# A change to a kernel

A Trainium2 kernel in raw Bass. Each change is traced through the code before it is run; then its result is given, and at the end why.

## The inputs

From the reference program:

~~~python
kernel_name = 'mk_rec_standalone_d1_rec_r8_705aee'
_drawn_inputs = setup_inputs
def setup_inputs(seed: int=0):
    np.random.seed(seed)
    _w = jnp.asarray
    def _rec_inputs():
        import jax
        import jax.numpy as jnp
        _rk = jax.random.key(seed)
        r_input = jax.random.randint(jax.random.fold_in(_rk, 1), (512, 200), 23, 149997, jnp.int32)
        return r_input
    r_input = _rec_inputs()
    def _L0_rec_setup():
        import jax, jax.numpy as jnp
        import numpy as np
        NTOKEN = 18750
        NINP = 64
        NHID = 2 * NINP
        NEDGE = 300000
        B, L = (64, 200)
        def gcn_conv(x, W, b, src, dst, n):
            h = x @ W
            deg = jnp.zeros((n,), h.dtype).at[dst].add(1.0) + 1.0
            dinv = jax.lax.rsqrt(deg)
            norm = dinv[src] * dinv[dst]
            agg = jax.ops.segment_sum(h[src] * norm[:, None], dst, num_segments=n)
            return agg + h * (dinv * dinv)[:, None] + b
        key = jax.random.key(seed)
        ks = jax.random.split(key, 8)
        def xavier(k, shape):
            scale = (2.0 / (shape[0] + shape[1])) ** 0.5
            return scale * jax.random.normal(k, shape, jnp.float32)
        emb = xavier(ks[0], (NTOKEN, NINP)).at[0].set(0.0)
        W1 = xavier(ks[1], (NINP, NHID))
        b1 = jnp.zeros((NHID,), jnp.float32)
        W2 = xavier(ks[2], (NHID, NINP))
        b2 = jnp.zeros((NINP,), jnp.float32)
        edge_index = jax.random.randint(ks[3], (2, NEDGE), 0, NTOKEN, dtype=jnp.int32).astype(jnp.int64)
        inp = jax.random.randint(ks[4], (B, L), 0, NTOKEN, dtype=jnp.int32).astype(jnp.int64)
        input_timestamp = jax.random.randint(ks[5], (B, L), 0, 37500, dtype=jnp.int32).astype(jnp.int64)
        return {'emb': emb, 'W1': W1, 'b1': b1, 'W2': W2, 'b2': b2, 'input': inp, 'input_timestamp': input_timestamp, 'edge_index': edge_index}
    _L0_rec_all = _L0_rec_setup()
    _L0_rec_in = {k: v for k, v in _L0_rec_all.items() if k in ('emb', 'W1', 'b1', 'W2', 'b2', 'input_timestamp', 'edge_index')}
    del _L0_rec_all
    return {'r_input': r_input, 'L0_rec_emb': _L0_rec_in['emb'], 'L0_rec_W1': _L0_rec_in['W1'], 'L0_rec_b1': _L0_rec_in['b1'], 'L0_rec_W2': _L0_rec_in['W2'], 'L0_rec_b2': _L0_rec_in['b2'], 'L0_rec_input_timestamp': _L0_rec_in['input_timestamp'], 'L0_rec_edge_index': _L0_rec_in['edge_index']}
def setup_inputs(seed=0):
    import zlib
    import numpy as np
    out = dict(_drawn_inputs(seed))
    spreads = {'L0_rec_b1': (0.0, 0.1), 'L0_rec_b2': (0.0, 0.1)}
    factors = {'L0_rec_emb': 8.0, 'L0_rec_W1': 8.0}
    for name, (base, spread) in spreads.items():
        noise = np.random.default_rng([zlib.crc32(name.encode()), seed]).standard_normal(out[name].shape)
        drawn = base * np.exp(spread * noise) if base else spread * noise
        out[name] = jnp.asarray(drawn.astype(out[name].dtype))
    for name, factor in factors.items():
        out[name] = (out[name] * factor).astype(out[name].dtype)
    return out
~~~

## The kernel

This version passes the check below. Parts that the changes do not touch are left out, as marked.

~~~python
# ... lines 1 to 3 stand in the diff
ALU = mybir.AluOpType
ACT = mybir.ActivationFunctionType
AX = mybir.AxisListType
F32 = mybir.dt.float32
BF16 = mybir.dt.bfloat16
I32 = mybir.dt.int32
I16 = mybir.dt.int16
P = 128
NODES, F, HID, EDGES = 18750, 64, 128, 300000
BATCH, SEQ = 512, 200
REQS = BATCH * SEQ
RT = REQS // P
LAST = NODES - 1
OG = 10
# ... lines 18 to 24 stand in the diff
PADB = BB * NBATCH
FULLB = NODES // P
TAIL = NODES - FULLB * P
PARTS = 3
ROW = PARTS * F
ARENA = 260 * ROW
CHUNKS, SB = 5, 16
COLS = (1 << SB) // P
# ... lines 33 to 41 left out
HH = 8
TT = 4
HALVES = EC // HH
HU = 6
SUP, SPE, WIN = 3, 38, 3
CELLS = BLOCKS // WIN
ST = SPE * CELLS
ZB0 = SPE * SUP
ZB = BLOCKS - ZB0
ZT, ZLAST = 18, 10
DT = (ZB - 1) * ZT + ZLAST
OV, THIRD = 48, 17
OT = 3 * SPE
ZOFF = (SPE + 1) * 512 - ZB0 * P
HIGH = SPE + 1
BT = 4
NB = -(-ST // BT)
NPAIR = -(-NB // 2)
GT = -(-ST // P)
DZ, DO = GT * P, GT * P + ZT * ZB
RING = 18
OHRING = 6
UR = 4
FREE_FROM = 24
# ... lines 66 to 78 stand in the diff
            return ctx.enter_context(nc.sbuf_tensor(name, shape, dt))
        def sem(name):
            return ctx.enter_context(nc.semaphore(name))
# ... lines 82 to 84 left out
        acc = arena[:, PADB * ROW:PADB * ROW + 2 * PADB * F].bitcast(F32)
        acc3 = acc.rearrange("p (b f) -> p b f", f=F)
# ... lines 87 to 113 left out
        src_of, beyond, o_list = k_e[:, 0:P].bitcast(I32), k_e[:, P:2 * P], k_e[:, 2 * P:3 * P]
# ... lines 115 to 117 left out
        io_r = sb("io_r", [P, RT], I32)
# ... lines 119 to 127 left out
        zring = sb("zring", [P, RING, ROW], BF16)
        zoh = sb("zoh", [P, RING, P], BF16)
        ooh = sb("ooh", [P, OHRING, SUP * P], BF16)
        res = sb("res", [P, 2, BB * F], F32)
# ... lines 132 to 146 left out
        ahead = sb("ahead", [P, 2, GT + 1], F32)
        row_f = sb("row_f", [P, GT + 1], F32)
# ... lines 149 to 155 stand in the diff
        lead_h = sb("lead_h", [P, 2, ROWS], BF16)
        tmp = sb("tmp", [P, SUP, F], F32)
# ... lines 158 to 166 left out
        rowf = sb("rowf", [P, 1], F32)
# ... lines 168 to 178 left out
        b1r = sb("b1r", [HID, P], F32)
        b2r = sb("b2r", [P, F], F32)
        w12 = sb("w12", [P, P], F32)
        c12 = sb("c12", [P, F], F32)
        req = sb("req", [P, RT], I32)
        oidx = sb("oidx", [P, 2, ROUND], I32)
        reqkey = sb("reqkey", [P, RT], F32)
        top8 = sb("top8", [P, 8], F32)
# ... lines 187 to 201 stand in the diff
        xoh = diff[:, 0:P // 2].bitcast(BF16)
        xends = sb("xends", [1, 2], F32)
        xends_i = sb("xends_i", [1, 2], I32)
# ... lines 205 to 207 left out
        py = [psum[2:4], psum[4:6]]
# ... lines 209 to 220 left out
        step = sem("step")
# ... lines 222 to 264 left out
        evac = sem("evac")
# ... lines 266 to 268 left out
        gathered = [sem(f"gathered{u}") for u in range(RING)]
        zmm = sem("zmm")
        z_evac = sem("z_evac")
# ... lines 272 to 282 left out
        held = sem("held")
# ... lines 284 to 295 left out
        tab1_out = [sem(f"tab1_out{n}") for n in range(UR)]
        tab_in = [sem(f"tab_in{n}") for n in range(4)]
# ... lines 298 to 310 stand in the diff
        put = [sem(f"put{q}") for q in range(QG)]
        block = ctx.enter_context(nc.Block())
        OH_STEP = 2 * HU - HU // 3
        HFREE = 8
        FREE = 2
        PIECES = [(0, 37), (37, 74), (74, 110), (110, BLOCKS)]
# ... lines 317 to 321 left out
        def cut_last():
            what, stride, src, dst, before, wide, cut = steps[-1]
# ... lines 324 to 376 left out
        def open_batch(sl):
            return CELLS * sl // BT
        def close_batch(sl):
# ... lines 380 to 385 stand in the diff
                if layer or sl not in LATE:
# ... lines 387 to 389 left out
            if layer == 0:
                for sl in LATE:
# ... lines 392 to 399 stand in the diff
                while left and given + len(now) < goal and (left[0][2] or j >= wait_until):
                    now = now + [left.pop(0)]
                    kind, blk, n = now[-1]
# ... lines 403 to 408 left out
        PLAN, MINI = zip(*(planned(layer) for layer in range(2)))
        ITEMS = [[item for now in plan for item in now] for plan in PLAN]
        FIRST_ITEM = [[sum(len(now) for now in plan[:j]) for j in range(NB + 1)] for plan in PLAN]
        NI = len(ITEMS[0])
# ... lines 413 to 415 left out
        def units_of(layer):
# ... lines 417 to 419 left out
            return sorted(((b, n, min(at, NB)) for b, n, at in units), key=lambda unit: unit[2])
        UNITS = [units_of(layer) for layer in range(2)]
# ... lines 422 to 429 stand in the diff
            return layer * len(range(u, NI, RING))
# ... lines 431 to 439 left out
        PREPARED = prep_at(GT - 1) + 6
        LIST_AT = PREPARED + 3
# ... lines 442 to 453 left out
        def _(sp):
# ... lines 455 to 488 left out
            def unit_out(layer, u, b, n):
                if layer == 0:
                    sp.wait_ge(unit_lo, u + 1)
                    sp.dma_start(table1[b * P:(b + n) * P, :].rearrange("(b p) f -> p b f", p=P),
# ... lines 493 to 504 stand in the diff
                    sp.wait_ge(rel_out, 16 * (p * 2 * BT // P + 1))
                sp.dma_start(srow[:, p % 2, :],
                             srel[p * 2 * BT:(p + 1) * 2 * BT, :].rearrange("t e -> (t e)").rearrange("(a x) -> a x", a=1)
                             .to_broadcast([P, 2 * BT * P])).then_inc(srow_in[p % 2], 16)
            rel_store(0)
            for layer in range(2):
                lag = LAG if layer == 0 else 4
                for p in range(NPAIR):
                    for j in (2 * p - 7, 2 * p - 6):
# ... lines 514 to 519 left out
                        for unit in units_at(layer, j - lag):
# ... lines 521 to 526 stand in the diff
                if layer == 0:
                    for p in range(2):
                        sources_in(1, p)
                    for n in range(UR):
                        sp.wait_ge(tab1_out[n], 16 * TAB1[n])
                    sp.wait_ge(ymm, NB + FREE)
                    sp.wait_ge(redone, 1)
# ... lines 534 to 546 stand in the diff
            pool.iota(it_y[:, 0:1], pattern=[[1, 1]], base=0, channel_multiplier=1).then_inc(iotas, 1)
            pool.iota(iorep[:, :, :], pattern=[[1, BLOCKS], [0, TT]], base=0, channel_multiplier=0,
# ... lines 549 to 554 left out
            for k in range(7, SB):
                dst, bits, q = sgn_l[:, k - 7, :], SB - 7, k - 7
# ... lines 557 to 571 left out
            def cell_rows(g):
# ... lines 573 to 576 left out
                pool.indirect_dma_start(
                    out=cell_row[:, g % 2, :], out_offset=None, in_=flat,
                    in_offset=bass.IndirectOffsetOnAxis(ap=begin[:, g:g + 1], axis=0)).then_inc(cell_in[g % 2], 16)
# ... lines 580 to 583 left out
            pool.wait_ge(begin_ready, 2)
# ... lines 585 to 590 stand in the diff
                rows_of = (table, table1)[layer]
# ... lines 592 to 594 left out
                else:
                    for n in range(UR):
                        pool.wait_ge(tab1_out[n], 16 * TAB1[n])
                between = {}
                if layer == 0:
                    for g in range(1, GT):
# ... lines 601 to 606 stand in the diff
                        what(*((g, g + 1) if what is rank_rows else (g,)))
                    if kind != "z" and not listed:
                        pool.wait_ge(o_sources, 1)
                        listed = True
                    col = n * ZB + blk if kind == "z" else ZT * ZB + n * SPE + blk
                    pool.wait_ge(zmm, layer * NI + i + 1)
# ... lines 613 to 618 stand in the diff
                with pool.If(many >= 1):
                    pool.wait_ge(x_begin, layer + 1)
                    pool.dma_start(k_a.rearrange("p (q e) -> p q e", e=P), line.rearrange("(q p) e -> p q e", p=P)).then_inc(x_keys, 16)
                    with pool.Fori(0, ALL) as t:
                        pool.wait_ge(x_idx, t + (layer * ALL + 1))
                        pool.sem_inc(held, 1)
                        pool.indirect_dma_start(
                            out=zring[:, 0, :], out_offset=None, in_=rows_of,
                            in_offset=bass.IndirectOffsetOnAxis(ap=xsrc[:, 0:1], axis=0)).then_inc(x_got[layer], 16)
                    pool.wait_ge(x_sums, layer + 1)
                    if layer == 0:
                        for n in range(UR):
                            pool.wait_ge(tab1_out[n], 16 * TAB1[n])
                        for lo, up in PIECES:
                            pool.dma_start(table1[lo * P:up * P, :].rearrange("(b p) f -> p b f", p=P),
# ... lines 634 to 675 stand in the diff
        def _(act):
# ... lines 677 to 738 left out
            for layer in range(2):
                for j in range(NB + LAG):
                    if j < NB:
                        act.wait_ge(ymm, layer * NB + j - 1 + FREE)
                        for h in range(2):
                            act.wait_ge(gmm, 2 * layer * NB + 2 * j + h + 1)
                            act.activation(grow[:, j % 2, h * 2 * ROW:(h + 1) * 2 * ROW], pg[h][:, 0:2 * ROW],
                                           ACT.Copy).then_inc(evac, 1)
                    if layer == 0 and 1 <= j < RANKED:
                        rank(EARLY + (j - 1) // 2, (j - 1) % 2)
                    if layer == 0:
                        for u, b, n in units_at(0, j - 3):
                            act.wait_ge(unit_x, u + 1)
                            if u >= UR:
                                act.wait_ge(tab1_out[u % UR], 16 * (u // UR))
                            act.activation(xpart[:, u % UR, 0:n, 0, :], acc3[:, b:b + n, :], ACT.Copy).then_inc(unit_hi, 1)
                        for u, b, n in units_at(0, j - 5):
                            act.wait_ge(unit_res, u + 1)
                            act.activation(xpart[:, u % UR, 0:n, 1, :], b3(xres[:, u % UR, 0:n * F]), ACT.Copy).then_inc(unit_mid, 1)
# ... lines 758 to 764 stand in the diff
        def _(pe):
            visits = Count(pe, "pe_visits")
            pe.sem_inc(hist_mm, HFREE)
            pe.sem_inc(ymm, FREE)
            pe.sem_inc(zmm, RING)
# ... lines 770 to 775 left out
            def count_half(bank, h, n, steps=None):
                blk = halves[h][:, P * HH:(P + BLOCKS) * HH].rearrange("p (s j t) -> p s j t", s=HH // TT, t=TT)
# ... lines 778 to 868 left out
            for layer in range(2):
# ... lines 870 to 878 left out
                def gather(j, t, k):
                    w = (j * BT + t) % CELLS
                    e = (j % 2 * BT + t) * P
                    table_to(w * WIN + k)
                    mm = pe.matmul(pg[t // 2][:, t % 2 * ROW:(t % 2 + 1) * ROW], s_oh[:, j // 2 % 2, k, e:e + P],
                                   xtab[:, (w * WIN + k) * ROW:(w * WIN + k + 1) * ROW], start=(k == 0), stop=(k == WIN - 1))
                    if t % 2 and k == WIN - 1:
                        mm.then_inc(gmm, 1)
# ... lines 887 to 893 left out
                def rows_in(item):
                    i = place[item]
                    pe.wait_ge(gathered[i % RING], 16 * (i // RING + 1 + ring_used(layer, i % RING)))
                    return i % RING
                def z_tiles(j):
                    mini = []
                    for item in PLAN[layer][j]:
                        kind, blk, n = item
# ... lines 902 to 908 stand in the diff
                            u = rows_in(item)
                            pe.matmul(pz[:, 0:ROW], zoh[:, u, :], zring[:, u, :], start=False,
                                      stop=(n == (ZT if blk < ZB - 1 else ZLAST) - 1)).then_inc(zmm, 1)
# ... lines 912 to 934 left out
                def scatter(j, t, k):
                    c = j * BT + t
                    if c >= ST:
                        return
                    sl, w = c // CELLS, c % CELLS
                    if w == 0 and k == 0:
                        own_rows(sl)
                    mm = pe.matmul(sums(sl, k), dwin[:, j % 2, t, k * P:(k + 1) * P], grow[:, j % 2, t * ROW:(t + 1) * ROW],
                                   start=False, stop=(w == CELLS - 1 and k >= 1))
                    if k == SUP - 1 and (t == BT - 1 or c == ST - 1):
                        mm.then_inc(ymm, 1)
# ... lines 946 to 949 left out
                for j in range(NB):
                    pe.wait_ge(d_ready, layer * NB + j + 1)
                    if layer == 0:
# ... lines 953 to 955 left out
                        if j == LIST_AT + LIST_STEP * 17 + 2:
                            pe.wait_ge(o_ready, 1)
                            pe.wait_ge(lanes_ready, GT)
                            pe.transpose(pt[:, 0:OT], o_list[0:OT, :], ident[0:OT, 0:OT]).then_inc(o_tr, 1)
                        if j == LIST_AT + LIST_STEP * 17 + 6:
                            pe.wait_ge(bad_ready, 1)
# ... lines 962 to 974 stand in the diff
                with pe.If(many >= 1):
# ... lines 976 to 980 left out
                    with pe.Fori(0, ALL) as t:
# ... lines 982 to 984 left out
                        pe.sem_inc(held, 1)
# ... lines 986 to 998 left out
        def _(dve):
# ... lines 1000 to 1003 left out
            def note(ins):
                at[0] += 1
                ins.then_inc(step, 1)
            def link(ins):
                at[0] += 1
                ins.then_inc(step, 1)
                dve.wait_ge(step, at[0])
# ... lines 1011 to 1120 left out
            def requests(n):
                t0, t1 = (ccol[:, q, 0:RT] for q in range(2))
                if n == 0:
                    dve.wait_ge(req_in, 16)
                    link(dve.tensor_copy(t0.bitcast(F32), req[:, :]))
                    link(dve.tensor_scalar(t1.bitcast(F32), t0.bitcast(F32), 0.0, float(NODES), ALU.is_lt, ALU.mult))
# ... lines 1127 to 1139 stand in the diff
                    if n == RND0 + 3:
                        dve.wait_ge(count_tr, 1)
# ... lines 1142 to 1251 left out
            for h in range(2):
# ... lines 1253 to 1256 left out
                link(dve.tensor_scalar(z_at[:, at_z], got_z, 15, None, ALU.logical_shift_right))
            link(dve.tensor_scalar(sidx[:, 0:ZT * ZB], sidx[:, 0:ZT * ZB], float(NODES), None, ALU.min))
# ... lines 1259 to 1264 stand in the diff
                link(dve.tensor_scalar(inside[:, GT:GT + 1], rowf[:, :], float(ZB - 1), None, ALU.is_equal))
                link(dve.tensor_scalar(bad[0:ZB, GT + 1:GT + 2], z_rows[0:ZB, ZLAST * P - 1:ZLAST * P], end[0:ZB],
                                       inside[0:ZB, GT:GT + 1], ALU.is_lt, ALU.mult))
            def prepare(j):
                for name, g in prep_steps(j):
# ... lines 1270 to 1275 stand in the diff
                    link(dve.memset(o_rows, 0.0))
                    dve.sem_inc(o_clear, 1)
# ... lines 1278 to 1308 left out
            for layer in range(2):
# ... lines 1310 to 1324 left out
                def late_out(sl):
# ... lines 1326 to 1331 left out
                    dve.tensor_tensor(rows, rows, tmp[:, :, :], ALU.add).then_inc(mini_out, 1)
# ... lines 1333 to 1341 left out
                            late_out(MINI[layer][j])
                def units_step(j):
# ... lines 1344 to 1350 stand in the diff
                            dve.wait_ge(y_evac, layer * SPE + sl + 1)
                        add = c12 if layer == 0 else b2r
# ... lines 1353 to 1358 left out
                    for u, b, n in units_at(layer, j - 2):
                        dve.wait_ge(unit_sum, u + 1)
                        dve.tensor_tensor(acc3[:, b:b + n, :], acc3[:, b:b + n, :],
                                          dinv[:, b:b + n].unsqueeze(2).to_broadcast([P, n, F]), ALU.mult).then_inc(unit_x, 1)
# ... lines 1363 to 1391 left out
                for j in range(NB):
# ... lines 1393 to 1406 left out
                    if layer and j == NB - 1:
                        dve.wait_ge(d_ready, 2 * NB)
# ... lines 1409 to 1420 stand in the diff
                    units_step(j)
                if layer == 0:
# ... lines 1423 to 1426 left out
                    link(dve.tensor_scalar(nreq[:, 1:2], nrf[:, 7:8], 1.0, None, ALU.max))
                    link(dve.tensor_scalar(nmore[:, 0:MORE], io_r[0:1, 0:MORE], 8.0, float(DONE8), ALU.mult, ALU.add))
# ... lines 1429 to 1434 stand in the diff
                        chain.add()
                        dve.max(top8[:, :], reqkey[:, :]).then_inc(x_chain, 1)
                        dve.wait_ge(x_chain, chain.value())
                        chain.add()
                        dve.match_replace(reqkey[:, :], top8[:, :], reqkey[:, :], 0.0).then_inc(x_chain, 1)
                        dve.wait_ge(x_chain, chain.value())
                        chain.add()
                        dve.tensor_copy(comp[:, bass.ds(r * 8 + DONE8, 8)], top8[:, :]).then_inc(x_chain, 1)
                        dve.wait_ge(x_chain, chain.value())
                    many = dve.value_load(flag[0:1, 0:1], min_val=0, max_val=1)
                with dve.If(many >= 1):
# ... lines 1446 to 1454 left out
                    if layer == 0:
                        for n in range(UR):
                            dve.wait_ge(tab1_out[n], 16 * TAB1[n])
# ... lines 1458 to 1464 stand in the diff
                    for c in range(CHUNKS):
                        dve.wait_ge(x_turn, layer * CHUNKS + c + 1)
                        dve.sem_inc(held, 1)
                        key = k_a[:, c * COLS:(c + 1) * COLS].bitcast(I32)
                        to = k_b[:, c * COLS:(c + 1) * COLS]
                        t0, t1, t2, t3 = (half[:, q * COLS:(q + 1) * COLS].bitcast(I32) for q in range(4))
# ... lines 1471 to 1487 left out
                    with dve.Fori(0, ALL) as t:
# ... lines 1489 to 1502 left out
                        with dve.Fori(0, s + 1) as j:
# ... lines 1504 to 1506 left out
                            dve.tensor_scalar(xoh, colf[:, :], xblk[:, bass.ds(at_blk, 1)], xdsf[:, 0:1],
                                              ALU.add, ALU.is_equal).then_inc(x_oh, 1)
# ... lines 1509 to 1515 left out
                    if layer == 0:
                        then(dve.tensor_tensor(acc3, acc3, by_root, ALU.mult))
                        for a in range(PARTS):
                            then(dve.tensor_copy(xtab4[:, :, a, :], acc3))
                            if a < PARTS - 1:
# ... lines 1521 to 1529 stand in the diff
    import concourse.bacc as bacc
    from concourse.bass_utils import run_bass_kernel_spmd
    nc = bacc.Bacc("TRN2", target_bir_lowering=False, num_devices=1)
    arrays, args = {}, []
    for name in _INS:
        a = np.ascontiguousarray(inputs[name])
        arrays["in_" + name] = a
        args.append(nc.dram_tensor("in_" + name, a.shape, mybir.dt.from_np(a.dtype), kind="ExternalInput").ap())
# ... lines 1538 to 1541 left out
~~~

## The check

Each version is built for the chip and then run in the instruction-level simulator with its race detector on. The run must end, and the outputs must be finite and agree with the reference within bounds. A version can fail by a data race, a semaphore race, a deadlock, NaN or inf, wrong values, a read of memory that it has not written, or a refusal by the build. The simulator fills memory that was never written with NaN and refuses most reads of bytes that still belong to an earlier tile.

## Change 1, to the kernel above

~~~diff
--- before.py
+++ after.py
@@ -1,3 +1,4 @@
+import math
 from contextlib import ExitStack
 import concourse.bass as bass
 from concourse import mybir
@@ -18,7 +19,7 @@
 QG = 14
 ROUND = OG * QG
 RCOLS = -(-RT // ROUND) * ROUND
-FILL = 25
+FILL = 16
 BLOCKS = -(-NODES // P)
 BB = 8
 NBATCH = 19
@@ -66,13 +67,36 @@
 RND0, RND1 = 3, 23
 DONE8 = (RND1 - RND0) * 8
 MORE = (RT - DONE8) // 8
+SLOT = 4 * P
+NROWS = SPE * SLOT
+EG, SG = 6, 2
+EARLY_COLS = EG * OG
+PER_PART, TOO_LATE = 100, 1e-4
+def slot_of(z):
+    return z + z * 37 // 256
+EMPTY = [s for s in range(SPE) if s not in [slot_of(z) for z in range(ZB)]]
+LAST_AT = slot_of(ZB - 1) * SLOT + SUP * P + LAST % P
+def key_of(row):
+    bits = ((1 << 15) - 1 - row) << 10
+    return math.ldexp(1 + bits / (1 << 23), 1) if bits < 1 << 23 else math.ldexp(1 + (bits % (1 << 23)) / (1 << 23), 1 + (bits >> 23))
+def groups_with(column):
+    for groups in range(1, SPE):
+        mean = PER_PART * (groups * SLOT - sum(s < groups for s in EMPTY) * P) / NODES
+        term = total = math.exp(-mean)
+        for n in range(1, column + 1):
+            term *= mean / n
+            total += term
+        if total < TOO_LATE:
+            return groups
+    return SPE
+GROUPS = [groups_with((q + 1) * OG - 1) for q in range(EG)]
 def gcn_program(nc, r_input, emb, w1, b1, w2, b2, edges, out):
     table = nc.dram_tensor("table", (PADB * P, ROW), BF16, kind="Internal").ap()
     srel = nc.dram_tensor("srel", (GT * P, P), I16, kind="Internal").ap()
     line = nc.dram_tensor("line", (ALL, P), F32, kind="Internal").ap()
     over = nc.dram_tensor("over", (GT * P, OV), F32, kind="Internal").ap()
     table1 = nc.dram_tensor("table1", (BLOCKS * P, ROW), BF16, kind="Internal").ap()
-    nodes = nc.dram_tensor("nodes", (NODES, F), F32, kind="Internal").ap()
+    nodes = nc.dram_tensor("nodes", (NROWS, F), F32, kind="Internal").ap()
     ctx = ExitStack()
     with ctx:
         def sb(name, shape, dt):
@@ -149,7 +173,7 @@
         row_i = sb("row_i", [P, GT + 1], I32)
         inside = sb("inside", [P, GT + 1], F32)
         begin = sb("begin", [P, GT + 1], I32)
-        bad = sb("bad", [P, GT + 3], F32)
+        bad = sb("bad", [P, GT + 4], F32)
         bad_h = sb("bad_h", [P, 1], BF16)
         flag = sb("flag", [1, 1], I32)
         lead = sb("lead", [P, 2, ROWS], I32)
@@ -187,15 +211,14 @@
         comp = sb("comp", [P, RCOLS], F32)
         ccol = dl[:, 0:2 * RCOLS].bitcast(I32).rearrange("p (q t) -> p q t", q=2)
         cnt = sb("cnt", [P, 1], F32)
-        nreq = sb("nreq", [1, 2], I32)
+        nreq = sb("nreq", [1, 3], I32)
         nrf = sb("nrf", [1, 8], F32)
         nmore = sb("nmore", [1, MORE + 2], F32)
         nmore_i = sb("nmore_i", [1, 1], I32)
         pbase = sb("pbase", [P, 1], F32)
         odd = sb("odd", [P, 1], F32)
         odd_i = sb("odd_i", [P, 1], I32)
-        lrow = sb("lrow", [P, F], F32)
-        fill = zring[:, :, :].rearrange("p u f -> p (u f)")[:, 0:2 * FILL * F].bitcast(F32)
+        fill = res[:, :, :].rearrange("p n f -> p (n f)")[:, 0:FILL * F]
         xblk = stepsum[:, :]
         xsrc = sb("xsrc", [P, 1], I32)
         xdsf = sb("xdsf", [P, 1], F32)
@@ -298,13 +321,11 @@
         x_sums = sem("x_sums")
         x_out = sem("x_out")
         redone = sem("redone")
-        nodes_out = sem("nodes_out")
         counts = sem("counts")
         picked = sem("picked")
         counts_in = sem("counts_in")
         count_tr = sem("count_tr")
         last_in = sem("last_in")
-        fill_ready = sem("fill_ready")
         filled = sem("filled")
         out_idx = sem("out_idx")
         round_done = sem("round_done")
@@ -380,6 +401,8 @@
             return (CELLS * (sl + 1) - 1) // BT
         LISTED, LIST_STEP, LATE_STEP = 150, 4, 25
         LATE = [sl for sl in range(SPE) if close_batch(sl) - 3 < LISTED]
+        Z_ORDER = [list(range(ZB)), [ZB - 1] + list(range(ZB - 1))]
+        Z_PLACE = [[places.index(blk) for blk in range(ZB)] for places in Z_ORDER]
         def planned(layer):
             due = {}
             for sl in range(SPE):
@@ -392,8 +415,8 @@
                     at = LISTED + 4 + LATE_STEP * LATE.index(sl)
                     late[at] = sl
                     due[at] = due.get(at, []) + [("m", sl, third) for third in range(3)]
-            left = [("z", blk, n) for blk in range(ZB) for n in range(ZT if blk < ZB - 1 else ZLAST)]
-            total, given, items, wait_until = len(left) + OT, 0, [], 10 * layer
+            left = [("z", blk, n) for blk in Z_ORDER[layer] for n in range(ZT if blk < ZB - 1 else ZLAST)]
+            total, given, items, wait_until = len(left) + OT, 0, [], 12 * layer
             for j in range(NB):
                 now = due.get(j, [])
                 goal = total * (j + 1) // NB if j < NB - 4 else total
@@ -422,8 +445,23 @@
         NU = len(UNITS[0])
         LAG = 9
         assert all(b[2] - a[2] > LAG + 1 or b[2] == NB for a, b in zip(UNITS[0], UNITS[0][UR:]))
-        NODES_OUT = sum((b < FULLB) + (b + n > FULLB) for b, n, _ in UNITS[1])
+        def stores(b, n):
+            if b < ZB0:
+                return [(b, n, b // SUP * SLOT)]
+            return [(b + i, 1, slot_of(b + i - ZB0) * SLOT + SUP * P) for i in range(n)]
+        NODE_ROWS = [part for b, n, _ in UNITS[1] for part in stores(b, n)]
+        X_ROWS = 64 + 16 * len(NODE_ROWS)
         TAB1 = [(NU - n + UR - 1) // UR for n in range(UR)]
+        LAST_UNIT = [u for u, (b, n, at) in enumerate(UNITS[1]) if b == FULLB][0]
+        def rows_out(upto, n):
+            return 16 * (TAB1[n] + sum(len(stores(b, blocks)) for b, blocks, _ in UNITS[1][n:upto:UR]))
+        def units_for(q):
+            own = [u for u, (b, n, at) in enumerate(UNITS[1]) if min(rows for _, _, rows in stores(b, n)) < GROUPS[q] * SLOT]
+            return max(own) + 1
+        UPTO = [units_for(q) for q in range(EG)]
+        STORED_AT = [UNITS[1][upto - 1][2] + 10 for upto in UPTO]
+        FILL_FROM, FILL_STEP, FILLS = 16, 2, RT // FILL
+        SCATTER_AT = 2 * (FILL_FROM + FILL_STEP * FILLS) + 16
         def units_at(layer, j):
             return [(u, b, n) for u, (b, n, at) in enumerate(UNITS[layer]) if at == j]
         def ring_used(layer, u):
@@ -493,12 +531,21 @@
                                  xpart[:, u % UR, 0:n, :, :].rearrange("p b a f -> p b (a f)")).then_inc(tab1_out[u % UR], 16)
                 else:
                     sp.wait_ge(unit_x, NU + u + 1)
-                    whole = min(n, FULLB - b)
-                    if whole:
-                        sp.dma_start(nodes[b * P:(b + whole) * P, :].rearrange("(b p) f -> p b f", p=P),
-                                     acc3[:, b:b + whole, :]).then_inc(nodes_out, 16)
-                    if whole < n:
-                        sp.dma_start(nodes[FULLB * P:NODES, :], acc3[0:TAIL, FULLB, :]).then_inc(nodes_out, 16)
+                    sp.wait_ge(tab1_out[u % UR], rows_out(u, u % UR))
+                    for b1, n1, row in stores(b, n):
+                        sp.dma_start(nodes[row:row + n1 * P, :].rearrange("(b p) f -> p b f", p=P),
+                                     acc3[:, b1:b1 + n1, :]).then_inc(tab1_out[u % UR], 16)
+            rows = out.rearrange("a b f -> (a b) f").rearrange("(p r t) f -> p r (t f)", p=P, t=FILL)
+            def fill_part(i):
+                if i == 0:
+                    for s in EMPTY:
+                        sp.dma_start(nodes[s * SLOT + SUP * P:(s + 1) * SLOT, :], acc3[:, BLOCKS, :]).then_inc(last_in, 16)
+                    sp.wait_ge(tab1_out[LAST_UNIT % UR], rows_out(LAST_UNIT + 1, LAST_UNIT % UR))
+                    sp.dma_start(fill.rearrange("p (t f) -> p t f", f=F),
+                                 nodes[LAST_AT:LAST_AT + 1, :].unsqueeze(1).to_broadcast([P, FILL, F])).then_inc(last_in, 16)
+                else:
+                    sp.wait_ge(last_in, 16 * (len(EMPTY) + 1))
+                    sp.dma_start(rows[:, i - 1, :], fill).then_inc(filled, 16)
             def sources_in(layer, p):
                 sp.wait_ge(s_ready, layer * NPAIR + max(p - 1, 0) + FREE)
                 if layer == 0:
@@ -521,6 +568,8 @@
                             unit_out(layer, *unit)
                     if layer == 0 or p >= 2:
                         sources_in(layer, p)
+                    if layer and p >= FILL_FROM and (p - FILL_FROM) % FILL_STEP == 0 and (p - FILL_FROM) // FILL_STEP <= FILLS:
+                        fill_part((p - FILL_FROM) // FILL_STEP)
                 for j in range(2 * NPAIR - 7, NB + lag + 1):
                     for unit in units_at(layer, j - lag):
                         unit_out(layer, *unit)
@@ -534,13 +583,7 @@
                     for n, (lo, up) in enumerate(PIECES):
                         sp.dma_start(xtab[:, lo * ROW:up * ROW].rearrange("p (b f) -> p b f", f=ROW),
                                      table1[lo * P:up * P, :].rearrange("(b p) f -> p b f", p=P)).then_inc(tab_in[n], 16)
-            sp.wait_ge(nodes_out, 16 * NODES_OUT)
-            sp.wait_ge(redone, 2)
-            sp.dma_start(lrow[:, :], nodes[LAST:LAST + 1, :].to_broadcast([P, F])).then_inc(last_in, 16)
-            rows = out.rearrange("a b f -> (a b) f").rearrange("(p r t) f -> p r (t f)", p=P, t=FILL)
-            sp.wait_ge(fill_ready, 1)
-            sp.dma_start(rows, fill.unsqueeze(1).to_broadcast([P, RT // FILL, FILL * F])).then_inc(filled, 16)
-            sp.wait_ge(filled, 16)
+            sp.wait_ge(filled, 16 * FILLS)
         @block.gpsimd
         def _(pool):
             pool.iota(io_r[:, :], pattern=[[1, RT]], base=0, channel_multiplier=0).then_inc(iotas, 1)
@@ -585,6 +628,26 @@
             pool.indirect_dma_start(
                 out=z_rows[0:ZB, :], out_offset=None, in_=flat,
                 in_offset=bass.IndirectOffsetOnAxis(ap=begin[0:ZB, GT:GT + 1], axis=0)).then_inc(z_in, 16)
+            result = out.rearrange("a b f -> (a b) f")
+            def early_gather(t):
+                if t == 0:
+                    pool.wait_ge(picked, 1)
+                    pool.wait_ge(last_in, 16 * (len(EMPTY) + 1))
+                if t % OG == 0:
+                    for n in range(UR):
+                        pool.wait_ge(tab1_out[n], rows_out(UPTO[t // OG], n))
+                pool.indirect_dma_start(
+                    out=acc[:, t * F:(t + 1) * F], out_offset=None, in_=nodes[0:GROUPS[t // OG] * SLOT, :],
+                    in_offset=bass.IndirectOffsetOnAxis(ap=oidx[:, 0, t:t + 1], axis=0)).then_inc(put[t // OG], 16)
+            def early_scatter(t):
+                if t == 0:
+                    pool.wait_ge(filled, 16 * FILLS)
+                if t % OG == 0:
+                    pool.wait_ge(put[t // OG], 16 * OG)
+                pool.indirect_dma_start(
+                    out=result, out_offset=bass.IndirectOffsetOnAxis(ap=oidx[:, 1, t:t + 1], axis=0),
+                    in_=acc[:, t * F:(t + 1) * F], in_offset=None,
+                    bounds_check=REQS - 1, oob_is_err=False).then_inc(put[t // OG], 16)
             rank_rows(1, 2)
             many = None
             for layer in range(2):
@@ -601,6 +664,13 @@
                         for at, what in ((prep_at(g) - 2, rank_rows), (prep_at(g) + 1, cell_rows)):
                             if what is cell_rows or g > 1:
                                 between.setdefault(FIRST_ITEM[0][max(at, 0)] + RING, []).append((what, g))
+                else:
+                    for q in range(EG):
+                        first = FIRST_ITEM[1][min(STORED_AT[q], NB)] + RING
+                        for n in range(OG):
+                            between.setdefault(min(first + 3 * n, NI), []).append((early_gather, q * OG + n))
+                    for t in range(SG * OG):
+                        between.setdefault(min(FIRST_ITEM[1][SCATTER_AT] + RING + 4 * t, NI), []).append((early_scatter, t))
                 listed = layer > 0
                 for i, (kind, blk, n) in enumerate(ITEMS[layer]):
                     for what, g in between.get(i, []):
@@ -613,6 +683,8 @@
                     pool.indirect_dma_start(
                         out=zring[:, i % RING, :], out_offset=None, in_=rows_of,
                         in_offset=bass.IndirectOffsetOnAxis(ap=sidx[:, col:col + 1], axis=0)).then_inc(gathered[i % RING], 16)
+                for what, g in between.get(NI, []):
+                    what(g)
                 if layer == 0:
                     pool.wait_ge(flag_ready, 1)
                     many = pool.value_load(flag[0:1, 0:1], min_val=0, max_val=1)
@@ -634,42 +706,59 @@
                                            xtab[:, lo * ROW:up * ROW].rearrange("p (b f) -> p b f", f=ROW)).then_inc(x_out, 16)
                         pool.wait_ge(x_out, 64)
                     else:
-                        pool.wait_ge(nodes_out, 16 * NODES_OUT)
-                        for lo, up in PIECES:
-                            up = min(up, FULLB)
-                            pool.dma_start(nodes[lo * P:up * P, :].rearrange("(b p) f -> p b f", p=P), acc3[:, lo:up, :]).then_inc(x_out, 16)
-                        pool.dma_start(nodes[FULLB * P:NODES, :], acc3[0:TAIL, FULLB, :]).then_inc(x_out, 16)
-                        pool.wait_ge(x_out, 144)
+                        for n in range(UR):
+                            pool.wait_ge(tab1_out[n], rows_out(NU, n))
+                        for b, n, rows in NODE_ROWS:
+                            pool.dma_start(nodes[rows:rows + n * P, :].rearrange("(b p) f -> p b f", p=P),
+                                           acc3[:, b:b + n, :]).then_inc(x_out, 16)
+                        pool.wait_ge(x_out, X_ROWS)
+                        pool.wait_ge(filled, 16 * FILLS)
+                        for q in range(SG):
+                            pool.wait_ge(put[q], 2 * 16 * OG)
+                        pool.dma_start(fill.rearrange("p (t f) -> p t f", f=F),
+                                       nodes[LAST_AT:LAST_AT + 1, :].unsqueeze(1).to_broadcast([P, FILL, F])).then_inc(x_out, 16)
+                        pool.wait_ge(x_out, X_ROWS + 16)
+                        pool.dma_start(result.rearrange("(p r t) f -> p r (t f)", p=P, t=FILL),
+                                       fill.unsqueeze(1).to_broadcast([P, RT // FILL, FILL * F])).then_inc(x_out, 16)
+                        pool.wait_ge(x_out, X_ROWS + 32)
                     pool.nop()
                 pool.sem_inc(redone, 1)
-            result = out.rearrange("a b f -> (a b) f")
             pool.wait_ge(counts, 1)
             most = pool.value_load(nreq[0:1, 0:1], min_val=0, max_val=RT)
             rounds = pool.value_load(nreq[0:1, 1:2], min_val=1, max_val=RCOLS // ROUND)
+            again = pool.value_load(nreq[0:1, 2:3], min_val=0, max_val=RT)
             pool.sem_inc(round_done, 1)
-            pool.wait_ge(nodes_out, 16 * NODES_OUT)
+            for n in range(UR):
+                pool.wait_ge(tab1_out[n], rows_out(NU, n))
+            pool.wait_ge(filled, 16 * FILLS)
+            for q in range(EG):
+                pool.wait_ge(put[q], 16 * OG * (2 if q < SG else 1))
             with pool.Fori(0, rounds) as r:
                 pool.wait_ge(out_idx, r + 1)
                 pool.sem_inc(held, 1)
                 for q in range(QG):
-                    with pool.If(most > r * ROUND + q * OG):
+                    with pool.If((again if q < EG else most) > r * ROUND + q * OG):
                         for t in range(q * OG, (q + 1) * OG):
                             pool.indirect_dma_start(
                                 out=acc[:, t * F:(t + 1) * F], out_offset=None, in_=nodes,
                                 in_offset=bass.IndirectOffsetOnAxis(ap=oidx[:, 0, t:t + 1], axis=0)).then_inc(gathered[q], 16)
-                pool.wait_ge(filled, 16)
-                for q in range(QG):
-                    with pool.If(most > r * ROUND + q * OG):
+                for q in range(EG):
+                    with pool.If(again > r * ROUND + q * OG):
                         pool.wait_ge(gathered[q], (r + 1) * (16 * OG) + 16 * ring_used(2, q))
                         pool.sem_inc(held, 1)
+                for q in [*range(SG, QG), *range(SG)]:
+                    with pool.If((again if q < SG else most) > r * ROUND + q * OG):
+                        if q >= EG:
+                            pool.wait_ge(gathered[q], (r + 1) * (16 * OG) + 16 * ring_used(2, q))
+                            pool.sem_inc(held, 1)
                         for t in range(q * OG, (q + 1) * OG):
                             pool.indirect_dma_start(
                                 out=result, out_offset=bass.IndirectOffsetOnAxis(ap=oidx[:, 1, t:t + 1], axis=0),
                                 in_=acc[:, t * F:(t + 1) * F], in_offset=None,
                                 bounds_check=REQS - 1, oob_is_err=False).then_inc(put[q], 16)
                 for q in range(QG):
-                    with pool.If(most > r * ROUND + q * OG):
-                        pool.wait_ge(put[q], (r + 1) * (16 * OG))
+                    with pool.If((again if q < SG else most) > r * ROUND + q * OG):
+                        pool.wait_ge(put[q], (r + 1) * (16 * OG) + 16 * OG * ((q < EG) + (q < SG)))
                         pool.sem_inc(held, 1)
                 pool.sem_inc(round_done, 1)
         @block.scalar
@@ -758,7 +847,7 @@
             act.wait_ge(counts, 1)
             rounds = act.value_load(nreq[0:1, 1:2], min_val=1, max_val=RCOLS // ROUND)
             with act.Fori(0, rounds) as r:
-                act.wait_ge(picked, 1)
+                act.wait_ge(picked, 2)
                 act.wait_ge(round_done, r + 1)
                 act.copy(oidx[:, :, :], ccol[:, :, bass.ds(r * ROUND, ROUND)]).then_inc(out_idx, 1)
         @block.tensor
@@ -902,7 +991,7 @@
                         if kind == "z":
                             if n == 0:
                                 if blk or layer:
-                                    pe.wait_ge(z_evac, layer * ZB + blk)
+                                    pe.wait_ge(z_evac, layer * ZB + Z_PLACE[layer][blk])
                                 table_to(ZB0 + blk)
                                 pe.matmul(pz[:, 0:ROW], ident_h[:, :], xtab[:, (ZB0 + blk) * ROW:(ZB0 + blk + 1) * ROW],
                                           start=True, stop=False)
@@ -962,13 +1051,15 @@
                             pe.wait_ge(o_sources, 1)
                             pe.matmul(pt[:, 0:1], ones[:, :], bad_h[:, :], start=True, stop=True).then_inc(bad_mm, 1)
                     z_tiles(j)
-                    for t in range(BT):
-                        if t % 2 == 0:
-                            pe.wait_ge(evac, 2 * layer * NB + 2 * j + t // 2 + 1 + FREE)
-                        for k in range(WIN):
-                            if j + 1 < NB:
-                                gather(j + 1, t, k)
-                            scatter(j, t, k)
+                    for h in range(2):
+                        pe.wait_ge(evac, 2 * layer * NB + 2 * j + h + 1 + FREE)
+                        if j + 1 < NB:
+                            for t in (2 * h, 2 * h + 1):
+                                for k in range(WIN):
+                                    gather(j + 1, t, k)
+                        for t in (2 * h, 2 * h + 1):
+                            for k in range(SUP):
+                                scatter(j, t, k)
                 if layer == 0:
                     pe.wait_ge(flag_ready, 1)
                     many = pe.value_load(flag[0:1, 0:1], min_val=0, max_val=1)
@@ -1127,13 +1218,27 @@
                     link(dve.tensor_tensor(t0.bitcast(F32), t0.bitcast(F32), t1.bitcast(F32), ALU.add))
                     link(dve.tensor_scalar(req[:, :], t0.bitcast(F32), 0.0, float(NODES - 1), ALU.max, ALU.min))
                 elif n == 1:
-                    link(dve.tensor_scalar(t0, io_r[:, :], -1.0, float(RT - 1 + (1 << 15)), ALU.mult, ALU.add))
-                    link(dve.tensor_scalar(t1, t0, 15, None, ALU.logical_shift_left))
-                    link(dve.tensor_tensor(t0, t1, req[:, :], ALU.bitwise_or))
+                    t2 = reqkey[:, :].bitcast(I32)
+                    link(dve.tensor_scalar(t2, req[:, :], 7, None, ALU.logical_shift_right))
+                    link(dve.tensor_scalar(t0, t2, 171.0, None, ALU.mult))
+                    link(dve.tensor_scalar(t0, t0, 9, 7, ALU.logical_shift_right, ALU.logical_shift_left))
+                    link(dve.tensor_tensor(t0, t0, req[:, :], ALU.add))
+                    link(dve.tensor_scalar(t1, t2, float(-ZB0), 0.0, ALU.add, ALU.max))
+                    link(dve.tensor_scalar(t2, t1, 37.0, None, ALU.mult))
+                    link(dve.tensor_scalar(t2, t2, 8, None, ALU.logical_shift_right))
+                    link(dve.tensor_tensor(t2, t2, t1, ALU.add))
+                    link(dve.tensor_scalar(t1, t2, 9, None, ALU.logical_shift_left))
+                    link(dve.tensor_scalar(t2, req[:, :], P - 1, None, ALU.bitwise_and))
+                    link(dve.scalar_tensor_tensor(out=t1, in0=t1, scalar=float(SUP * P), in1=t2, op0=ALU.add, op1=ALU.add))
+                    link(dve.tensor_scalar(reqkey[:, :], req[:, :], float(ZB0 * P), None, ALU.is_ge))
+                    link(dve.copy_predicated(t0.bitcast(F32), t2, t1.bitcast(F32)))
+                    link(dve.tensor_scalar(t1, t0, -1.0, float((1 << 20) + (1 << 15) - 1), ALU.mult, ALU.add))
+                    link(dve.tensor_scalar(t0, t1, 10, None, ALU.logical_shift_left))
+                    link(dve.tensor_tensor(t0, t0, io_r[:, :], ALU.bitwise_or))
                 elif n == 2:
                     link(dve.tensor_scalar(t1.bitcast(F32), req[:, :], float(LAST), None, ALU.is_lt))
                     note(dve.tensor_reduce(cnt[:, :], t1.bitcast(F32), AX.X, ALU.add))
-                    note(dve.tensor_scalar(pbase[:, :], rowf[:, :], float(RT), float(RT - 1), ALU.mult, ALU.add))
+                    note(dve.tensor_scalar(pbase[:, :], rowf[:, :], float(RT), None, ALU.mult))
                     link(dve.tensor_tensor(reqkey[:, :], t0.bitcast(F32), t1.bitcast(F32), ALU.mult))
                     dve.sem_inc(counts_in, 1)
                 elif n < RND1:
@@ -1259,6 +1364,27 @@
             dve.sem_inc(sources_ready, 1)
             link(dve.tensor_tensor(dl[:, DZ:DO].rearrange("p (n b) -> p n b", b=ZB), z_at.rearrange("p (n b) -> p n b", b=ZB),
                                    zbase[:, :].unsqueeze(1).to_broadcast([P, ZT, ZB]), ALU.subtract))
+            def places(keys_of, bits_of, to, t0, t1, bounds):
+                link(dve.tensor_scalar(to[:, 0, :], bits_of, 10, (1 << 15) - 1, ALU.logical_shift_right, ALU.bitwise_and))
+                link(dve.tensor_scalar(to[:, 0, :], to[:, 0, :], -1.0, float((1 << 15) - 1), ALU.mult, ALU.add))
+                for lo, up, rows in bounds:
+                    note(dve.tensor_scalar(to[:, 0, lo:up], to[:, 0, lo:up], float(rows - 1), None, ALU.min))
+                link(dve.tensor_scalar(t0.bitcast(I32), bits_of, 1023, None, ALU.bitwise_and))
+                link(dve.tensor_scalar(t1, t0.bitcast(I32), pbase[:, 0:1], None, ALU.add))
+                link(dve.tensor_scalar(t0, keys_of, 0.0, float(1 << 20), ALU.is_equal, ALU.mult))
+                link(dve.tensor_tensor(to[:, 1, :], t0, t1, ALU.add))
+                dve.sem_inc(picked, 1)
+            def early_checks():
+                for q in range(EG):
+                    bound_q = key_of(GROUPS[q] * SLOT - 1)
+                    of = comp[:, q * OG:(q + 1) * OG]
+                    note(dve.scalar_tensor_tensor(out=beyond[:, q * OG:(q + 1) * OG], in0=of, scalar=bound_q, in1=of,
+                                                  op0=ALU.is_lt, op1=ALU.mult))
+                dve.wait_ge(step, at[0])
+                link(dve.tensor_reduce(inside[:, 1:2], beyond[:, 0:EARLY_COLS], AX.X, ALU.max))
+                link(dve.tensor_scalar(bad[:, GT + 3:GT + 4], inside[:, 1:2], 0.0, None, ALU.is_gt))
+                link(dve.tensor_scalar(inside[0:1, 1:2], nrf[:, 0:1], float(ROUND), None, ALU.is_gt))
+                link(dve.tensor_tensor(bad[0:1, GT + 3:GT + 4], bad[0:1, GT + 3:GT + 4], inside[0:1, 1:2], ALU.max))
             def z_checks():
                 end = behind[:, GT:GT + 1].bitcast(F32)
                 link(dve.tensor_scalar(bad[0:ZB, GT:GT + 1], z_rows[0:ZB, ZT * P - 1:ZT * P], end[0:ZB], None, ALU.is_lt))
@@ -1270,6 +1396,12 @@
                     {"begin": begins, "rel": sources, "dst": targets}[name](g)
                 if j == RANKED + 1:
                     rows_by_act(EARLY, GT, 2 * GT)
+                if j == LIST_AT - 6:
+                    places(comp[:, 0:EARLY_COLS], comp[:, 0:EARLY_COLS].bitcast(I32), oidx[:, :, 0:EARLY_COLS],
+                           src_of[:, 0:EARLY_COLS].bitcast(F32), beyond[:, 0:EARLY_COLS],
+                           [(q * OG, (q + 1) * OG, GROUPS[q] * SLOT) for q in range(EG)])
+                if j == LIST_AT - 5:
+                    early_checks()
                 if j == LIST_AT - 4:
                     z_checks()
                 if j == LIST_AT - 3:
@@ -1344,7 +1476,7 @@
                     for u, b, n in units_at(layer, j - 1):
                         sl = b // SUP
                         if b >= ZB0:
-                            dve.wait_ge(z_evac, layer * ZB + b + n - ZB0)
+                            dve.wait_ge(z_evac, layer * ZB + Z_PLACE[layer][b + n - 1 - ZB0] + 1)
                         elif layer == 0 and sl in LATE:
                             dve.wait_ge(mini_out, LATE.index(sl) + 1)
                         else:
@@ -1409,12 +1541,7 @@
                         cb = comp[:, 0:RCOLS].bitcast(I32)
                         half_ring = WIN * BT * P
                         t0, t1 = keys[:, half_ring:half_ring + RCOLS], keys[:, 2 * ALL - RCOLS:2 * ALL]
-                        link(dve.tensor_scalar(ccol[:, 0, :], cb, (1 << 15) - 1, None, ALU.bitwise_and))
-                        link(dve.tensor_scalar(t0.bitcast(I32), cb, 15, 1023, ALU.logical_shift_right, ALU.bitwise_and))
-                        link(dve.tensor_scalar(t1, t0.bitcast(I32), -1.0, pbase[:, 0:1], ALU.mult, ALU.add))
-                        link(dve.tensor_scalar(t0, comp[:, 0:RCOLS], 0.0, float(1 << 20), ALU.is_equal, ALU.mult))
-                        link(dve.tensor_tensor(ccol[:, 1, :], t0, t1, ALU.add))
-                        dve.sem_inc(picked, 1)
+                        places(comp[:, 0:RCOLS], cb, ccol, t0, t1, [(0, RCOLS, NROWS)])
                 dve.wait_ge(ymm, (layer + 1) * NB + FREE)
                 taken_out(NB - 2, NB)
                 for j in range(NB, NB + LAG):
@@ -1429,6 +1556,7 @@
                     link(dve.tensor_scalar(nmore[:, 0:MORE], nmore[:, 0:MORE], nrf[:, 0:1], None, ALU.is_lt))
                     link(dve.tensor_reduce(nmore[:, MORE:MORE + 1], nmore[:, 0:MORE], AX.X, ALU.add))
                     link(dve.tensor_scalar(nmore_i[:, :], nmore[:, MORE:MORE + 1], 1.0, None, ALU.max))
+                    link(dve.tensor_tensor(nreq[:, 2:3], nreq[:, 0:1], flag[:, :], ALU.mult))
                     dve.sem_inc(counts, 1)
                     more = dve.value_load(nmore_i[0:1, 0:1], min_val=1, max_val=MORE)
                     with dve.Fori(0, more) as r:
@@ -1458,7 +1586,10 @@
                         for p in range(2):
                             dve.wait_ge(srow_in[p], 16 * (len(range(p, NPAIR, 2)) + 1))
                     else:
-                        dve.wait_ge(nodes_out, 16 * NODES_OUT)
+                        for n in range(UR):
+                            dve.wait_ge(tab1_out[n], rows_out(NU, n))
+                        for q in range(EG):
+                            dve.wait_ge(put[q], 16 * OG * (2 if q < SG else 1))
                     then(dve.tensor_tensor(acc3, xtab4[:, :, 0, :], xtab4[:, :, 1, :], ALU.add))
                     then(dve.tensor_tensor(acc3, acc3, xtab4[:, :, 2, :], ALU.add))
                     dve.sem_inc(x_begin, 1)
@@ -1521,9 +1652,6 @@
                                 then(dve.tensor_tensor(acc3, acc3, xtab4[:, :, a, :], ALU.subtract))
                     dve.sem_inc(x_sums, 1)
                     dve.nop()
-            dve.wait_ge(last_in, 16)
-            link(dve.tensor_copy(fill.rearrange("p (t f) -> p t f", f=F), lrow[:, :].unsqueeze(1).to_broadcast([P, FILL, F])))
-            dve.sem_inc(fill_ready, 1)
 _INS = ["r_input", "L0_rec_emb", "L0_rec_W1", "L0_rec_b1", "L0_rec_W2", "L0_rec_b2", "L0_rec_edge_index"]
 def kernel(**inputs):
     import numpy as np
~~~

### Trace

1. The hunks, in order.
- Constants: `FILL` 25 to 16. New `SLOT`=512, `NROWS`=38*512=19456, `EG`=6, `SG`=2, `slot_of`, `key_of`, `GROUPS`.
- DRAM `nodes` is resized. `bad` gains a column and `nreq` a third element. `fill` moves from `zring` to `res`.
- `nodes_out` and `fill_ready` go. `tab1_out` now also counts the layer 1 stores.
- `Z_ORDER` and `Z_PLACE`: block 146 comes first in layer 1; `wait_until` is 12.
- SP: `stores`, and `fill_part` at every second pair.
- Pool: `early_gather`, `early_scatter`, reworked rounds, `put` shared by gathers and scatters.
- Activation: waits `picked` 2.
- PE: gathers and scatters are grouped by half.
- DVE: new request keys, `places`, `early_checks`, `nreq[2]`.

2. Sizes. BLOCKS=147, ZB0=114, ZB=33, CELLS=49, ST=1862, NB=466, NPAIR=233. `res` holds 2*8*64=1024 floats and `fill` takes 16*64=1024, so it fits exactly. RT/FILL=50=`FILLS`. Earlier users of `res` are left out.

3. Row mapping. For b<114, `b*171>>9` is b//3 (146*171=24966, 48), so the row is 128(b+b//3)+r, which equals `b//SUP*SLOT` plus the block offset. For z=b-114 the row is 512*slot+384+r. Empty slots are 7, 15, 23, 31 and 37, five of them, and 33+5=38. slot_of(32)=36, so `LAST_AT`=18432+384+61, which is node 18749. SP's `stores` agree. Closed.

4. Keys. (2^20+32767-row)<<10 is 0x40000000 plus at most 2^25: a positive finite float whose order follows its bits. Arithmetic stays below 2^24 before the shift, as the Trainium skill's VectorE page requires for exact integers in fp32. The position (<800) fills the low ten bits, so keys are unique. A zero key gives row 32767, clamped, and output index at least 2^20, above REQS-1, hence skipped. The mask for `copy_predicated` is 1.0 or 0.0 read as int bits. `reqkey` is scratch there and is rewritten at n==2. Closed.

5. PE order. Does grouping break PSUM? `gather(j+1,t,k)` for half h follows `pe.wait_ge(evac, ...2*j + h + 1 + FREE)`, so `pg[h]` has been copied. The second t's start clears bits after the first t's group has finished. At j=465 only t=0,1 scatter; c==1861 increments `ymm` at t=1, k=2. The totals are unchanged.

6. Layer 1 z order. PE waits 33+`Z_PLACE`: block 32 has place 0, block 0 has place 1. The total of items is 32*18+10+114=700. At j=12 the goal is 700*13//466=19, so the ten items of block 146 fit at about j=12 to 13. `units_of` and the evacuation code are left out; the DVE's wait uses the matching place.

7. Can `fill_part(0)` wait on a store SP has not issued? It runs at p=16, after units for j=25,26 with lag 4, that is, units at 21 and 22. Block 146's unit should fall around 14 to 16, already issued. `last_in` reaches 96 by five empty-slot stores plus the fill load; parts 1..50 wait for 96. The last part is at p=116. `filled` ends at 800. The empty stores read `acc3[:, 147]`, inside 152 blocks; who first wrote it is left out.

8. `tab1_out`. SP waits `rows_out(u, u%UR)` before each unit, so the previous unit on that semaphore has landed in full, and a full total cannot come from a mixture of units. Layer 1 increments follow the layer 0 waits. Closed.

9. `early_gather` overwrites acc blocks 0..59. For q=0 the mean needed is near 26, about 10 groups, so blocks 0..29 are stored while columns 0..9 are overwritten. For q=5 about 35 groups, blocks to about 104 stored, columns 50..59. The DRAM source is limited to `nodes[0:GROUPS*SLOT]`, and every unit below that bound is waited for. Closed.

10. Can Pool stall the units it waits for? It waits only after issuing items of ten further batches plus 18, or all the remaining items where fewer are left. SP reaches the store at p about (at+10)/2, which needs gathers to about batch at+2. PE can go that far. For scatter t=10, `FIRST_ITEM[1][248]+18+40` lies after q=1's gathers, near batch 235. No cycle.

11. `put` totals. q<2: ten gathers and ten scatters, 320. q=2..5: 160 before the rounds, 320 after round 0. q>=6: 160. The waits `(r+1)*160+160*((q<EG)+(q<SG))` match. With the flag clear `again` is 0, so q<2 is skipped. A count above 140 raises the flag; the expected maximum is near 125.

12. Who rewrites `oidx`? Early gathers and scatters read `oidx[:, 0, t:t+1]` and `oidx[:, 1, t:t+1]`. Later Activation runs `act.copy(oidx[:, :, :], ccol[...]).then_inc(out_idx, 1)` after `picked` 2 and `round_done` 1. DVE to Activation is ordered by `picked`. Is Activation ordered after the early DMAs?

13. On Pool the order is: `between.get(NI)` issues remaining early gathers, then `redone`, then value loads, then `pool.sem_inc(round_done, 1)`. After that come `pool.wait_ge(filled, ...)` and `pool.wait_ge(put[q], 16 * OG * ...)`. So the increment Activation waits for carries no completion of the early gathers issued at `between.get(NI)`. For q=5, about 35 groups include z blocks near the end of the order, so `STORED_AT[5]` is at or near NB and `between` puts those gathers at or near NI, directly before the increment. `picked` 2 is already given around DVE j==NB-1.

14. Does issue order on Pool close it? The Trainium skill's PSUM page says a sequencer-only semaphore instruction waits for dispatch of earlier instructions, not for their completion. The DMA page says SWDGE descriptors are computed by Q7 software and completion is known only by the full semaphore. The index read is therefore not shown to be finished when `round_done` becomes 1. At the end of each round the same increment stands behind all `put` waits; in round 0 no wait on `put[2]` to `put[5]` stands ahead of it. Other Activation waits in the left-out part could add an order, but none printed names `put`. If the index read counts as finished at issue, this closes; the skill does not say so.

15. Remaining places. `nreq[2]` reads `flag` where the DVE also loads it next without a wait. `early_checks` writes `bad[:, GT+3]` on all partitions. `src_of` and `beyond` as scratch at `LIST_AT-6` depend on left-out users. No further fault shows.

16. Weighing. Row arithmetic, semaphore totals and the deadlock candidates close. The open place is the WAR on `oidx`: the full-tile Activation copy against early indirect DMAs, with `round_done` raised ahead of the `put` waits. The forecast is a data race, with real doubt over how the index read is timed.

Verdict before the run: it fails with a data race (chance of passing: 45 in 100).

### Result

The version failed with a data race.

~~~text
RaceCondition: Single-core race (core 0)
WRITE(oidx) without proper synchronization with prior op READ(oidx) that updates put5 to 16, but this WRITE only waited on put5 >= 0.
Prior Instruction I-7805 :  PL DMACopy out=[dt.float32@arena_set+17792:[[24960, 128], [1, 64]]] in=[dt.float32@nodes_set:[[64, 18432], [1, 64]], dt.int32@oidx_set+50:[[280, 128], [1, 1]], R[Pool_last_index_7803]] queue=qPoolDynamic mode=Copy oob_is_err=True cce_op=AluOpType.bypass single_packet=False ant_dge_precooked=False  update:S[put5]+=16
Current Instruction I-14818 : ACT TensorCopy out=[dt.int32@oidx_set:[[280, 128], [1, 280]]] in=[dt.int32@dl_set:R[Activation_tmp_14823][[2628, 128], [840, 2], [1, 140]]]  update:S[out_idx]++1
~~~

## Why change 1 failed

Another version passed the same check. Against the failing version:

~~~diff
--- before.py
+++ after.py
@@ -205,6 +205,7 @@
         w12 = sb("w12", [P, P], F32)
         c12 = sb("c12", [P, F], F32)
         req = sb("req", [P, RT], I32)
+        eidx = sb("eidx", [P, 2, EARLY_COLS], I32)
         oidx = sb("oidx", [P, 2, ROUND], I32)
         reqkey = sb("reqkey", [P, RT], F32)
         top8 = sb("top8", [P, 8], F32)
@@ -638,14 +639,14 @@
                         pool.wait_ge(tab1_out[n], rows_out(UPTO[t // OG], n))
                 pool.indirect_dma_start(
                     out=acc[:, t * F:(t + 1) * F], out_offset=None, in_=nodes[0:GROUPS[t // OG] * SLOT, :],
-                    in_offset=bass.IndirectOffsetOnAxis(ap=oidx[:, 0, t:t + 1], axis=0)).then_inc(put[t // OG], 16)
+                    in_offset=bass.IndirectOffsetOnAxis(ap=eidx[:, 0, t:t + 1], axis=0)).then_inc(put[t // OG], 16)
             def early_scatter(t):
                 if t == 0:
                     pool.wait_ge(filled, 16 * FILLS)
                 if t % OG == 0:
                     pool.wait_ge(put[t // OG], 16 * OG)
                 pool.indirect_dma_start(
-                    out=result, out_offset=bass.IndirectOffsetOnAxis(ap=oidx[:, 1, t:t + 1], axis=0),
+                    out=result, out_offset=bass.IndirectOffsetOnAxis(ap=eidx[:, 1, t:t + 1], axis=0),
                     in_=acc[:, t * F:(t + 1) * F], in_offset=None,
                     bounds_check=REQS - 1, oob_is_err=False).then_inc(put[t // OG], 16)
             rank_rows(1, 2)
@@ -1397,7 +1398,7 @@
                 if j == RANKED + 1:
                     rows_by_act(EARLY, GT, 2 * GT)
                 if j == LIST_AT - 6:
-                    places(comp[:, 0:EARLY_COLS], comp[:, 0:EARLY_COLS].bitcast(I32), oidx[:, :, 0:EARLY_COLS],
+                    places(comp[:, 0:EARLY_COLS], comp[:, 0:EARLY_COLS].bitcast(I32), eidx[:, :, :],
                            src_of[:, 0:EARLY_COLS].bitcast(F32), beyond[:, 0:EARLY_COLS],
                            [(q * OG, (q + 1) * OG, GROUPS[q] * SLOT) for q in range(EG)])
                 if j == LIST_AT - 5:
~~~

The rule comes from the message: a write must be ordered after the completion of an earlier read, here `put5` reaching 16. It names the early gather I-7805 (`oidx_set+50`, so t=50, q=5) against Activation's I-14818, `act.copy(oidx[:, :, :], ...)`. That copy waits on `picked` 2 and `round_done` r+1.

For r=0, Pool raises `pool.sem_inc(round_done, 1)` before `pool.wait_ge(put[q], ...)`, so the copy had "only waited on put5 >= 0". In the earlier passing kernel the same increment was safe: the printed lines show no indirect DMA reading `oidx` before the first round, and later rounds raise `round_done` after all `put` waits.

The repair gives the early indices their own `eidx`: declared, written by `places`, read by `early_gather` and `early_scatter`. No printed line overwrites it, so the conflict is removed rather than hidden.

On a chip the order is missing too: the Trainium skill's DMA page makes the full semaphore the only completion signal. Yet both `places` calls take the same `comp` columns, so the overwrite stores equal rows and places wherever no clamp acts. Wrong data is therefore unlikely for ordinary counts (not run). A row past a group's bound would differ, but `early_checks` marks it in `bad`, likely leading to a redo.

The trace in hindsight. Steps 12 to 14 decided it: reuse of `oidx`, `round_done` ahead of the `put` waits, and q=5 gathers issued just before. One estimate is off: steps 9 and 13, "about 35 groups"; the message's 18432 node rows make `GROUPS[5]` 36, and 36 slots hold, besides z blocks, blocks up to 107, where step 9 put "about 104".

The result settles step 14's doubt: for this checker the index read lasts until `put5` is raised, and no left-out Activation wait ordered it. Step 14 did not ask whether the overwrite changes any value.

Steps 6, 7, 10 and 15 rested partly on left-out lines (`units_of`, the evacuation code, scratch users). The passing version keeps those lines and passed. Step 15 named no second fault.

To carry over. When a change makes indirect DMAs read an index tile earlier, check that the tile's next writer is ordered after those DMAs' completion, for instance by its own waits or by an increment that stands behind another engine's waits on their completion semaphores.
